# A change to a kernel

A Trainium2 kernel in Tile for eight cores. Each change is traced through the code before it is run; then its result is given, and at the end why.

## The inputs

From the reference program:

~~~python
kernel_name = 'mk_adaln_ffn_d2_seqx_r8_968af3'
~~~

The reference program's inputs, by name, type and shape, before any split over the cores:

~~~text
x: bfloat16 [32, 128, 128]
cond_512: bfloat16 [32, 64]
L0_cond_weight: bfloat16 [128, 128]
L0_cond_bias: bfloat16 [128]
L0_cond_affine_w: bfloat16 [128, 64]
L0_cond_affine_b: bfloat16 [128]
L0_ffn_Wg: bfloat16 [128, 8]
L0_ffn_W1: bfloat16 [8, 128, 176]
L0_ffn_W2: bfloat16 [8, 128, 176]
L0_ffn_W3: bfloat16 [8, 176, 128]
L0_ffn_Ws1: bfloat16 [128, 352]
L0_ffn_Ws2: bfloat16 [128, 352]
L0_ffn_Ws3: bfloat16 [352, 128]
L1_cond_down_project: bfloat16 [128, 32]
L1_cond_down_gamma: bfloat16 [64, 32]
L1_cond_down_beta: bfloat16 [64, 32]
L1_cond_up_project: bfloat16 [32, 128]
L1_cond_up_gamma: bfloat16 [64, 128]
L1_cond_up_beta: bfloat16 [64, 128]
L1_ffn_ln1_g: bfloat16 [128]
L1_ffn_ln1_b: bfloat16 [128]
L1_ffn_w_qkv: bfloat16 [128, 384]
L1_ffn_b_qkv: bfloat16 [384]
L1_ffn_w_o: bfloat16 [128, 128]
L1_ffn_b_o: bfloat16 [128]
L1_ffn_ln2_g: bfloat16 [128]
L1_ffn_ln2_b: bfloat16 [128]
L1_ffn_gate_w: bfloat16 [128, 8]
L1_ffn_gate_b: bfloat16 [8]
L1_ffn_W1: bfloat16 [8, 128, 512]
L1_ffn_b1: bfloat16 [8, 512]
L1_ffn_W2: bfloat16 [8, 512, 128]
L1_ffn_b2: bfloat16 [8, 128]
~~~

## The kernel

This version passes the check below.

~~~python
import functools
import numpy as np
import ml_dtypes
from contextlib import ExitStack
from concourse import bass, mybir
from concourse.libnrt import (TRN2_NUM_CORES_PER_NODE, PhysicalAddress, get_dma_mask_from_physical,
                              logical_to_physical_core_id)
F32 = mybir.dt.float32
BF16 = mybir.dt.bfloat16
ALU = mybir.AluOpType
ACT = mybir.ActivationFunctionType
AX = mybir.AxisListType
ALL = ("core_a", "core_b", "hbm")
def input_shard_spec():
    return {"x": (ALL, None, None), "cond_512": (ALL, None)}
def _const_table():
    p = np.arange(128)
    ident = np.eye(128, dtype=np.float32)
    fold = np.eye(128, dtype=np.float32)
    fold[127, :] = -1.0
    ejc = np.stack([np.where(p % 32 == 8 * j, -1.0, 0.0) for j in range(4)], axis=1)
    mask = np.stack([((p % 32) // 8 == j).astype(np.float32) for j in range(4)], axis=1)
    sel = np.zeros((128, 128), np.float32)
    for e in range(8):
        sel[e, 16 * e:16 * e + 16] = 1.0 / 16.0
    unit = np.zeros((128, 128), np.float32)
    unit[0, 127] = 1.0
    return (ident.astype(ml_dtypes.bfloat16),
            np.concatenate([fold, ejc, mask, sel, unit], axis=1).astype(ml_dtypes.bfloat16))
@functools.cache
def _phys(node_id_4):
    return [logical_to_physical_core_id(lg, node_id_4, trn_type="TRN2") for lg in range(TRN2_NUM_CORES_PER_NODE)]
def send_to_first(tc, cc, sem, every, mine):
    for arm in tc.SwitchCoreId([mybir.EngineType.Pool]):
        rank = arm.logical % 8
        phys = _phys(arm.node_id_4)
        first = (arm.logical - rank) % TRN2_NUM_CORES_PER_NODE
        dst = phys[first]
        pa = PhysicalAddress.from_phys(dst)
        cc.remote_dma(every[:, rank, :], mine, remote_sem=sem, pid=pa.pnc, routing_id=pa.rid,
                      dma_engine_mask=get_dma_mask_from_physical(phys[first + rank], dst))
        if rank == 0:
            total = sum(get_dma_mask_from_physical(phys[first + r], dst).bit_count() for r in range(8))
            cc.wait_inc(sem, total, acquire=[every])
def drain(*gens):
    for g in gens:
        for _ in g:
            pass
def weave(a, b, na=1, nb=1):
    live = [a, b]
    while live:
        for g, n in ((a, na), (b, nb)):
            if g in live:
                for _ in range(n):
                    if next(g, StopIteration) is StopIteration:
                        live.remove(g)
                        break
def kernel(tc, ins, outs):
    nc = tc.nc
    V, S, G, T, Y = nc.vector, nc.scalar, nc.gpsimd, nc.tensor, nc.sync
    out = outs[0]
    itab, ctab = [nc.inline_tensor(a, name=n) for a, n in zip(_const_table(), ("itab", "ctab"))]
    with ExitStack() as es:
        P1 = es.enter_context(tc.tile_pool(name="persist", bufs=1))
        W = es.enter_context(tc.tile_pool(name="work", bufs=2))
        H3 = es.enter_context(tc.tile_pool(name="hid", bufs=4))
        PA = es.enter_context(tc.tile_pool(name="psab", bufs=2, space=bass.MemoryType.PSUM))
        PM = es.enter_context(tc.tile_pool(name="psm", bufs=3, space=bass.MemoryType.PSUM))
        PS = es.enter_context(tc.tile_pool(name="pst", bufs=2, space=bass.MemoryType.PSUM))
        PC = es.enter_context(tc.tile_pool(name="psacc", bufs=1, space=bass.MemoryType.PSUM))
        def pt(name, shape, dt=BF16):
            return P1.tile(shape, dt, name=name)
        def wt(name, shape, dt=BF16):
            return W.tile(shape, dt, name=name, tag=name)
        def psa(shape=(128, 2, 256)):
            return PA.tile(list(shape), F32, name="ab", tag="ab")
        def psm(shape, dt=F32):
            return PM.tile(shape, dt, name="m", tag="m")
        def pss(shape, dt=F32):
            return PS.tile(shape, dt, name="t", tag="t")
        def row(name):
            return ins[name].rearrange("(o c) -> o c", o=1)
        def col(name):
            return ins[name].rearrange("(c o) -> c o", o=1)
        accs = PC.tile([128, 2, 256], F32, name="accs")
        identt = pt("identt", [128, 128])
        consts = pt("consts", [128, 392])
        cond = pt("cond", [4, 64])
        aw = pt("aw", [128, 64])
        wc = pt("wc", [128, 128])
        xtok = pt("xtok", [128, 4, 128])
        cA = pt("cA", [128, 2])
        cB = pt("cB", [128, 8])
        wg = pt("wg", [128, 8])
        ws1 = pt("ws1", [128, 384])
        ws2 = pt("ws2", [128, 384])
        ws3 = pt("ws3", [128, 3, 128])
        w1a = pt("w1a", [128, 8, 176])
        w2a = pt("w2a", [128, 8, 176])
        w3 = pt("w3", [128, 11, 128])
        dp = pt("dp", [128, 32])
        up = pt("up", [32, 128])
        gb = pt("gb", [64, 320])
        wqkv = pt("wqkv", [128, 384])
        wo = pt("wo", [128, 128])
        bo_row = pt("bo_row", [1, 128])
        gw = pt("gw", [128, 8])
        grow = pt("grow", [1, 8])
        m1 = pt("m1", [128, 8, 512])
        m2 = pt("m2", [128, 32, 128])
        b1r = pt("b1r", [1, 4096])
        b2 = pt("b2", [8, 128])
        Y.dma_start(out=cond[:], in_=ins["cond_512"][:, :])
        S.dma_start(out=aw[:], in_=ins["L0_cond_affine_w"][:, :])
        Y.dma_start(out=identt[:], in_=itab[:, :])
        S.dma_start(out=wc[:], in_=ins["L0_cond_weight"][:, :])
        G.dma_start(out=cA[:, 0:1], in_=col("L0_cond_affine_b"))
        G.dma_start(out=cA[:, 1:2], in_=col("L0_cond_bias"))
        xv = ins["x"].rearrange("s l c -> l s c")
        for h in range(2):
            Y.dma_start(out=xtok[:, 2 * h:2 * h + 2, :], in_=xv[:, 2 * h:2 * h + 2, :])
        Y.dma_start(out=ws1[:, 0:352], in_=ins["L0_ffn_Ws1"][:, :])
        Y.dma_start(out=ws2[:, 0:352], in_=ins["L0_ffn_Ws2"][:, :])
        for h in range(2):
            for w, n in ((w1a, "L0_ffn_W1"), (w2a, "L0_ffn_W2")):
                Y.dma_start(out=w[:, 4 * h:4 * h + 4, :], in_=ins[n][4 * h:4 * h + 4].rearrange("e c h -> c e h"))
        G.dma_start(out=wg[:], in_=ins["L0_ffn_Wg"][:, :])
        G.dma_start(out=gb[:, 0:32], in_=ins["L1_cond_down_gamma"][:, :])
        G.dma_start(out=gb[:, 32:64], in_=ins["L1_cond_down_beta"][:, :])
        G.dma_start(out=gb[:, 64:192], in_=ins["L1_cond_up_gamma"][:, :])
        Y.dma_start(out=ws3[:, 0:2, :], in_=ins["L0_ffn_Ws3"][0:256, :].rearrange("(c p) k -> p c k", p=128))
        Y.dma_start(out=ws3[0:96, 2, :], in_=ins["L0_ffn_Ws3"][256:352, :])
        Y.dma_start(out=w3[:], in_=ins["L0_ffn_W3"].rearrange("e h k -> (e h) k").rearrange("(p c) k -> p c k", c=11))
        Y.dma_start(out=consts[:], in_=ctab[:, :])
        Y.dma_start(out=wqkv[:], in_=ins["L1_ffn_w_qkv"][:, :])
        Y.dma_start(out=wo[:], in_=ins["L1_ffn_w_o"][:, :])
        ident = identt[:]
        fold = consts[:, 0:128]
        ejc = consts[:, 128:132]
        sel8 = consts[0:8, 136:264]
        unit = consts[0:1, 264:392]
        zeros = pt("zeros", [128, 128])
        V.memset(zeros[:], 0.0)
        warm = pt("warm", [128, 2], F32)
        S.activation(warm[:], zeros[:, 0:2], ACT.Silu)
        nhalf = pt("nhalf", [128, 4], F32)
        V.memset(nhalf[:], -0.5)
        ones1 = pt("ones1", [1, 128])
        V.memset(ones1[:], 1.0)
        V.memset(ws1[:, 352:384], 0.0)
        V.memset(ws2[:, 352:384], 0.0)
        V.memset(ws3[96:128, 2, :], 0.0)
        with tc.high_priority(offset=-3000):
            for _ in range(60):
                T.matmul(accs[:, 0, 0:128], zeros[:], zeros[:], start=True, stop=True)
        tr_ps = psm([128, 2, 128], BF16)
        T.transpose(tr_ps[0:64, 1, 0:4], cond[:], ident[0:4, 0:4])
        T.transpose(tr_ps[0:64, 0, :], aw[:], ident)
        wc_ps = psm([128, 128], BF16)
        T.transpose(wc_ps[:], wc[:], ident)
        awT = pt("awT", [64, 128])
        condT = pt("condT", [64, 4])
        wT = pt("wT", [128, 128])
        wT2 = pt("wT2", [128, 128], F32)
        V.tensor_copy(condT[:], tr_ps[0:64, 1, 0:4])
        V.tensor_copy(awT[:], tr_ps[0:64, 0, :])
        S.activation(wT2[:], wc_ps[:], ACT.Square)
        cAf = pt("cAf", [128, 2], F32)
        V.tensor_copy(cAf[:], cA[:])
        st_ps = pss([128, 8])
        T.matmul(st_ps[:, 0:4], awT[:], condT[:], start=True, stop=True)
        sT = pt("sT", [128, 4], F32)
        V.tensor_scalar(sT[:], st_ps[:, 0:4], 0.125, cAf[:, 0:1], ALU.mult, ALU.add)
        s2 = pt("s2", [128, 4], F32)
        V.tensor_tensor(s2[:], sT[:], sT[:], ALU.mult)
        V.tensor_copy(wT[:], wc_ps[:])
        d_ps = pss([128, 8])
        T.matmul(d_ps[:, 0:4], wT2[:], s2[:], start=True, stop=True)
        dd = pt("dd", [128, 4], F32)
        V.tensor_scalar(dd[:], d_ps[:, 0:4], 1e-8, None, ALU.add)
        dco = pt("dco", [128, 4], F32)
        G.tensor_tensor(dco[:], dd[:], nhalf[:], ALU.pow)
        G.dma_start(out=gb[:, 192:320], in_=ins["L1_cond_up_beta"][:, :])
        G.dma_start(out=dp[:], in_=ins["L1_cond_down_project"][:, :])
        G.dma_start(out=up[:], in_=ins["L1_cond_up_project"][:, :])
        for i, n in enumerate(["L1_ffn_ln1_g", "L1_ffn_ln1_b", "L1_ffn_ln2_g", "L1_ffn_ln2_b"]):
            G.dma_start(out=cB[:, i:i + 1], in_=col(n))
        G.dma_start(out=cB[:, 4:7], in_=ins["L1_ffn_b_qkv"].rearrange("(k c) -> c k", k=3))
        G.dma_start(out=bo_row[:], in_=row("L1_ffn_b_o"))
        G.dma_start(out=gw[:], in_=ins["L1_ffn_gate_w"][:, :])
        G.dma_start(out=grow[:], in_=row("L1_ffn_gate_b"))
        Y.dma_start(out=m1[:], in_=ins["L1_ffn_W1"].rearrange("e c h -> c e h"))
        Y.dma_start(out=b1r[:], in_=ins["L1_ffn_b1"].rearrange("e f -> (e f)").rearrange("(o f) -> o f", o=1))
        Y.dma_start(out=b2[:], in_=ins["L1_ffn_b2"][:, :])
        for h in range(2):
            Y.dma_start(out=m2[:, 16 * h:16 * h + 16, :],
                        in_=ins["L1_ffn_W2"][4 * h:4 * h + 4].rearrange("e f k -> (e f) k").rearrange("(c p) k -> p c k", p=128))
        weff = pt("weff", [128, 4, 128])
        for b in range(4):
            V.tensor_scalar(weff[:, b, :], wT[:], sT[:, b:b + 1], None, ALU.mult)
        xT = pt("xT", [128, 512])
        yf = pt("yf", [128, 512], F32)
        yT = pt("yT", [128, 512])
        for h in range(2):
            hs = slice(h * 256, h * 256 + 256)
            x_ps = psm([128, 256], BF16)
            for t in range(2):
                T.transpose(x_ps[:, t * 128:(t + 1) * 128], xtok[:, 2 * h + t, :], ident)
            S.copy(xT[:, hs], x_ps[:])
        for h in range(2):
            hs = slice(h * 256, h * 256 + 256)
            y_ps = psm([128, 256])
            for t in range(2):
                b = 2 * h + t
                sl = slice(b * 128, (b + 1) * 128)
                T.matmul(y_ps[:, t * 128:(t + 1) * 128], weff[:, b, :], xT[:, sl], start=True, stop=True)
            for t in range(2):
                b = 2 * h + t
                sl = slice(b * 128, (b + 1) * 128)
                if t == 0:
                    V.tensor_scalar(yf[:, sl], y_ps[:, 0:128], dco[:, b:b + 1], cAf[:, 1:2], ALU.mult, ALU.add)
                else:
                    S.activation(yf[:, sl], y_ps[:, 128:256], ACT.Identity, bias=cAf[:, 1:2], scale=dco[:, b:b + 1])
            V.tensor_scalar(yT[:, hs], yf[:, hs], 256.0, -256.0, ALU.min, ALU.max)
        w1p = pt("w1p", [128, 11, 128])
        w2p = pt("w2p", [128, 11, 128])
        def permute(h):
            for eng, dst, src in ((S.copy, w1p, w1a), (V.tensor_copy, w2p, w2a)):
                eng(dst[:, :, 64 * h:64 * h + 64],
                    src[:].rearrange("q e h -> q (e h)").rearrange("q (p c) -> q c p", c=11)[:, :, 64 * h:64 * h + 64])
        wd = pt("wd", [128, 4, 32])
        wu = pt("wu", [32, 4, 128])
        bor = pt("bor", [1, 128])
        zb = pt("zb", [128, 128])
        m1p = pt("m1p", [128, 8, 512])
        cBf = pt("cBf", [128, 8], F32)
        maskf = pt("maskf", [128, 4], F32)
        foldg = pt("foldg", [128, 128])
        g1c, b1c, g2c, b2c, bqc, bkc, bvc = [cBf[:, i:i + 1] for i in range(7)]
        def cond1():
            G.tensor_copy(cBf[:, 0:7], cB[:, 0:7])
            G.tensor_copy(maskf[:], consts[:, 132:136])
            dn_ps = pss([128, 4, 64])
            for b in range(4):
                T.matmul(dn_ps[:, b, :], condT[:, b:b + 1].broadcast_to([64, 128]), gb[:, 0:64], start=True, stop=True)
            dn = pt("dn", [128, 4, 64], F32)
            S.copy(dn[:], dn_ps[:])
            wdt = pt("wdt", [128, 4, 32], F32)
            G.tensor_tensor(wdt[:], dn[:, :, 0:32], dp[:].unsqueeze(1).broadcast_to([128, 4, 32]), ALU.mult)
            G.tensor_tensor(wd[:], wdt[:], dn[:, :, 32:64], ALU.add)
            yield
            us = pt("us", [32, 4, 256], F32)
            wut = pt("wut", [32, 4, 128], F32)
            for q in range(2):
                up_ps = psm([32, 2, 256])
                for i in range(2):
                    b = 2 * q + i
                    T.matmul(up_ps[:, i, :], condT[:, b:b + 1].broadcast_to([64, 32]), gb[:, 64:320], start=True, stop=True)
                bs = slice(2 * q, 2 * q + 2)
                S.copy(us[:, bs, :], up_ps[:])
                G.tensor_tensor(wut[:, bs, :], us[:, bs, 0:128], up[:].unsqueeze(1).broadcast_to([32, 2, 128]), ALU.mult)
                G.tensor_tensor(wu[:, bs, :], wut[:, bs, :], us[:, bs, 128:256], ALU.add)
                yield
            bo_ps = pss([1, 128])
            T.matmul(bo_ps[:], cB[:, 6:7], wo[:], start=True, stop=True)
            V.tensor_tensor(bor[:], bo_ps[:], bo_row[:], ALU.add)
            yield
        def fold1():
            G.tensor_scalar(foldg[:], fold, g2c, None, ALU.mult)
            G.tensor_copy(foldg[:, 127:128], cB[:, 3:4])
            for e in range(8):
                f_ps = psa((128, 512))
                T.matmul(f_ps[:], foldg[:], m1[:, e, :], start=True, stop=False)
                T.matmul(f_ps[:], unit, b1r[:, 512 * e:512 * e + 512], start=False, stop=True)
                S.copy(m1p[:, e, :], f_ps[:])
                yield
            z_ps = pss([128, 128])
            T.matmul(z_ps[:], sel8, b2[:], start=True, stop=True)
            S.copy(zb[:], z_ps[:])
            yield
        vaugs, mexps, nts = [], [], []
        for h in range(2):
            va = pt(f"vaug{h}", [128, 2, 16, 9])
            G.memset(va[:, :, :, 8:9], 1.0)
            me = pt(f"mexp{h}", [128, 2, 128])
            G.memset(me[:], 0.0)
            n2 = pt(f"n2{h}", [128, 2, 128])
            n2p = pt(f"n2p{h}", [128, 2, 128])
            G.memset(n2p[:], 1.0)
            vaugs.append(va)
            mexps.append(me)
            nts.append((n2, n2p))
        def gates(src, wmat, brow, box):
            lg_ps = pss([128, 2, 8])
            for t in range(2):
                T.matmul(lg_ps[:, t, :], src[:, t * 128:(t + 1) * 128], wmat, start=True, stop=brow is None)
                if brow is not None:
                    T.matmul(lg_ps[:, t, :], ones1[:], brow, start=False, stop=True)
            lg = wt("lg", [128, 2, 8], F32)
            V.tensor_copy(lg[:], lg_ps[:])
            mx = wt("mx", [128, 2, 8], F32)
            for t in range(2):
                V.max(mx[:, t, :], lg[:, t, :])
            df = wt("df", [128, 2], F32)
            V.tensor_tensor(df[:], mx[:, :, 0], mx[:, :, 1], ALU.subtract)
            th = wt("th", [128, 2], F32)
            S.activation(th[:], df[:], ACT.Tanh, scale=0.5)
            yield
            ga = wt("ga", [128, 2, 8], F32)
            gc = wt("gc", [128, 2, 8], F32)
            V.tensor_tensor(ga[:], lg[:], mx[:, :, 1:2].broadcast_to([128, 2, 8]), ALU.is_ge)
            V.tensor_tensor(gc[:], lg[:], mx[:, :, 0:1].broadcast_to([128, 2, 8]), ALU.is_ge)
            wl = wt("wl", [128, 2], F32)
            V.tensor_scalar(wl[:], th[:], -0.5, 0.5, ALU.mult, ALU.add)
            V.tensor_tensor(gc[:], gc[:], th[:].unsqueeze(2).broadcast_to([128, 2, 8]), ALU.mult)
            V.tensor_tensor(ga[:], ga[:], wl[:].unsqueeze(2).broadcast_to([128, 2, 8]), ALU.mult)
            ge = wt("ge", [128, 2, 128])
            V.tensor_tensor(ge[:].rearrange("p t (e r) -> p t e r", r=16),
                            ga[:].unsqueeze(3).broadcast_to([128, 2, 8, 16]),
                            gc[:].unsqueeze(3).broadcast_to([128, 2, 8, 16]), ALU.add)
            g_ps = pss([128, 256], BF16)
            for t in range(2):
                T.transpose(g_ps[:, t * 128:(t + 1) * 128], ge[:, t, :], ident)
            gt = wt("G", [128, 256])
            V.tensor_copy(gt[:], g_ps[:])
            box.append(gt)
            yield
        PAIRS = [(11, 12), (13, 0), (1, 2), (3, 4), (5, 6), (7, 8), (9, 10)]
        def ffn0(h, gbox, box):
            ts = slice(h * 256, (h + 1) * 256)
            y = yT[:, ts]
            acc = accs[:, h, :]
            def wts(c):
                if c < 11:
                    return w1p[:, c, :], w2p[:, c, :], w3[:, c, :]
                q = c - 11
                return ws1[:, 128 * q:128 * q + 128], ws2[:, 128 * q:128 * q + 128], ws3[:, q, :]
            def down(pair, hd):
                for i, c in enumerate(pair):
                    T.matmul(acc, wts(c)[2], hd[:, i, :], start=(c == 11 and h == 0), stop=(c == 10),
                             skip_group_check=True)
            late = None
            for k, pair in enumerate(PAIRS):
                pa = psa()
                pb = psm([128, 2, 256])
                for i, c in enumerate(pair):
                    T.matmul(pa[:, i, :], wts(c)[0], y, start=True, stop=True)
                for i, c in enumerate(pair):
                    T.matmul(pb[:, i, :], wts(c)[1], y, start=True, stop=True)
                sa = H3.tile([128, 2, 256], BF16, name="sa", tag="sa")
                hd = H3.tile([128, 2, 256], BF16, name="hd", tag="hd")
                S.activation(sa[:], pa[:], ACT.Silu)
                V.tensor_tensor(hd[:], sa[:], pb[:], ALU.mult)
                if late:
                    down(*late)
                i0 = 0 if pair[0] < 11 else 1
                if pair[1] < 11:
                    g0 = gbox[0]
                    V.tensor_tensor(hd[:, i0:2, :], hd[:, i0:2, :],
                                    g0[:].unsqueeze(1).broadcast_to([128, 2 - i0, 256]), ALU.mult)
                late = (pair, hd)
                yield
            down(*late)
            x1 = wt("x1", [128, 256])
            V.tensor_tensor(x1[:], acc, xT[:, ts], ALU.add)
            box.append(x1)
            yield
        def stats(src, nm):
            st = wt(nm + "st", [128, 2, 6], F32)
            mv = wt(nm + "mv", [128, 2, 2], F32)
            for t in range(2):
                V.bn_stats(st[:, t, :], src[:, t, :])
            for t in range(2):
                V.bn_aggr(mv[:, t, :], st[:, t, :])
            ve = wt(nm + "ve", [128, 2], F32)
            V.tensor_scalar(ve[:], mv[:, :, 1], 1e-5, None, ALU.add)
            rs = wt(nm + "rs", [128, 2], F32)
            G.tensor_tensor(rs[:], ve[:], nhalf[:, 0:2], ALU.pow)
            return mv, rs
        def attn_pre(h, x1, box):
            va, me = vaugs[h], mexps[h]
            dn = pss([32, 256])
            for t in range(2):
                T.matmul(dn[:, t * 128:(t + 1) * 128], wd[:, 2 * h + t, :], x1[:, t * 128:(t + 1) * 128], start=True, stop=True)
            act = wt("act", [32, 256])
            S.activation(act[:], dn[:], ACT.Relu)
            yield
            x2p = pss([128, 2, 128])
            for t in range(2):
                T.matmul(x2p[:, t, :], x1[:, t * 128:(t + 1) * 128], ident, start=True, stop=False)
                T.matmul(x2p[:, t, :], act[:, t * 128:(t + 1) * 128], wu[:, 2 * h + t, :], start=False, stop=True)
            x2 = wt("x2", [128, 2, 128], F32)
            S.copy(x2[:], x2p[:])
            mv, rs = stats(x2p, "l1")
            yield
            n = wt("n1", [128, 2, 128])
            for t in range(2):
                V.tensor_scalar(n[:, t, :], x2[:, t, :], mv[:, t, 0:1], rs[:, t:t + 1], ALU.subtract, ALU.mult)
            n_ps = pss([128, 256], BF16)
            for t in range(2):
                T.transpose(n_ps[:, t * 128:(t + 1) * 128], n[:, t, :], ident)
            hT = wt("hT", [128, 256])
            V.tensor_scalar(hT[:], n_ps[:], g1c, b1c, ALU.mult, ALU.add)
            yield
            qp = psm([128, 256])
            T.matmul(qp[:], wqkv[:, 0:128], hT[:], start=True, stop=True)
            kp = psm([128, 256])
            T.matmul(kp[:], wqkv[:, 128:256], hT[:], start=True, stop=True)
            vp = pss([128, 2, 128])
            for t in range(2):
                T.matmul(vp[:, t, :], hT[:, t * 128:(t + 1) * 128], wqkv[:, 256:384], start=True, stop=True)
            qb = wt("qb", [128, 2, 128])
            V.tensor_scalar(qb[:].rearrange("p s q -> p (s q)"), qp[:], bqc, None, ALU.add)
            kb = wt("kb", [128, 2, 128])
            S.activation(kb[:].rearrange("p s q -> p (s q)"), kp[:], ACT.Identity, bias=bkc)
            S.copy(va[:, :, :, 0:8], vp[:].rearrange("p s (h d) -> p s h d", d=8))
            qm = wt("qm", [128, 2, 4, 128])
            for j in range(4):
                V.tensor_scalar(qm[:, :, j, :], qb[:], maskf[:, j:j + 1], None, ALU.mult)
            yield
            for s in range(2):
                for gp in range(2):
                    sb = [psm([128, 4, 128]) for _ in range(2)]
                    for j in range(4):
                        for i in range(2):
                            r = slice(64 * gp + 32 * i, 64 * gp + 32 * i + 32)
                            T.matmul(sb[i][:, j, :], qm[r, s, j, :], kb[r, s, :], start=True, stop=True)
                    for i in range(2):
                        g = 2 * gp + i
                        V.reduce_max(me[:, s, :].rearrange("p (h d) -> p h d", d=8)[:, 4 * g:4 * g + 4, 0],
                                     sb[i][:], axis=AX.X)
                    yield
            box.append((x2, qm, kb))
        def attn_post(h, box, res):
            va, me = vaugs[h], mexps[h]
            x2, qm, kb = box[0]
            x3 = wt("x3", [128, 2, 128], F32)
            PTs = []
            for s in range(2):
                mt_ps = pss([128, 128], BF16)
                T.transpose(mt_ps[:], me[:, s, :], ident)
                mt = wt("mt", [128, 128])
                S.copy(mt[:], mt_ps[:])
                PT = wt("PT", [128, 4, 4, 128])
                PTs.append(PT)
                for gp in range(2):
                    rr = [slice(64 * gp + 32 * i, 64 * gp + 32 * i + 32) for i in range(2)]
                    sp = [psm([128, 4, 128]) for _ in range(2)]
                    for i in range(2):
                        T.matmul(sp[i][:].rearrange("p j q -> p (j q)"), kb[rr[i], s, :],
                                 qm[rr[i], s, :, :].rearrange("p j q -> p (j q)"), start=True, stop=False,
                                 skip_group_check=True)
                    for j in range(4):
                        for i in range(2):
                            T.matmul(sp[i][:, j, :], ejc[rr[i], j:j + 1].broadcast_to([32, 128]), mt[rr[i], :],
                                     start=False, stop=(j == 3), skip_group_check=True)
                    for i in range(2):
                        S.activation(PT[:, 2 * gp + i, :, :], sp[i][:], ACT.Exp, scale=float(1.0 / np.sqrt(8.0)))
                    yield
            for s in range(2):
                PT = PTs[s]
                op = pss([128, 16, 9])
                for hh in range(16):
                    T.matmul(op[:, hh, :], PT[:, hh // 4, hh % 4, :], va[:, s, hh, :], start=True, stop=True)
                rc = wt("rc", [128, 16], F32)
                V.reciprocal(rc[:], op[:, :, 8])
                ob = wt("ob", [128, 16, 8])
                V.tensor_tensor(ob[:], op[:, :, 0:8], rc[:].unsqueeze(2).broadcast_to([128, 16, 8]), ALU.mult)
                yield
                ot_ps = pss([128, 128], BF16)
                T.transpose(ot_ps[:], ob[:].rearrange("p h d -> p (h d)"), ident)
                oT = wt("oT", [128, 128])
                S.copy(oT[:], ot_ps[:])
                x3p = pss([128, 128])
                T.matmul(x3p[:], ones1[:], bor[:], start=True, stop=False)
                T.matmul(x3p[:], oT[:], wo[:], start=False, stop=True)
                V.tensor_tensor(x3[:, s, :], x3p[:], x2[:, s, :], ALU.add)
                yield
            mv, rs = stats(x3, "l2")
            n2, n2p = nts[h]
            for t in range(2):
                V.tensor_scalar(n2[:, t, :], x3[:, t, :], mv[:, t, 0:1], rs[:, t:t + 1], ALU.subtract, ALU.mult)
            G.tensor_copy(n2p[:, :, 0:127], n2[:, :, 0:127])
            yield
            n_ps = pss([128, 256], BF16)
            for t in range(2):
                T.transpose(n_ps[:, t * 128:(t + 1) * 128], n2[:, t, :], ident)
            h2T = wt("h2T", [128, 256])
            V.tensor_scalar(h2T[:], n_ps[:], g2c, b2c, ALU.mult, ALU.add)
            p_ps = pss([128, 256], BF16)
            for t in range(2):
                T.transpose(p_ps[:, t * 128:(t + 1) * 128], n2p[:, t, :], ident)
            nT = wt("nT", [128, 256])
            S.copy(nT[:], p_ps[:])
            yield
            gbox = []
            yield from gates(h2T, gw[:], grow[:], gbox)
            res.append((x3, nT, gbox[0]))
        def moe(h, x1, res, mines):
            x3, nT, g1 = res[0]
            acc = accs[:, h, :].rearrange("p (t c) -> p t c", t=2)
            for t in range(2):
                sl = slice(t * 128, (t + 1) * 128)
                T.matmul(acc[:, t, :], x1[:, sl], ident, start=(t == 0 and h == 0), stop=False, skip_group_check=True)
                T.matmul(acc[:, t, :], g1[:, sl], zb[:], start=False, stop=False, skip_group_check=True)
            late = []
            def down(c0, hd):
                for t in range(2):
                    for i in range(2):
                        T.matmul(acc[:, t, :], hd[:, i, t * 128:(t + 1) * 128], m2[:, c0 + i, :], start=False,
                                 stop=(c0 + i == 31), skip_group_check=True)
            for e in range(8):
                gps = pss([128, 256])
                T.matmul(gps[:], ident[:, 16 * e:16 * e + 1].broadcast_to([128, 128]), g1[:], start=True, stop=True)
                xe = H3.tile([128, 256], BF16, name="xe", tag="xe")
                V.tensor_tensor(xe[:], nT[:], gps[:], ALU.mult)
                for q in range(2):
                    k = 2 * e + q
                    u = psa() if h == 0 or k % 2 else psm([128, 2, 256])
                    for i in range(2):
                        c = 2 * q + i
                        T.matmul(u[:, i, :], m1p[:, e, 128 * c:128 * c + 128], xe[:], start=True, stop=True)
                    hd = H3.tile([128, 2, 256], BF16, name="mh", tag="mh")
                    if k % 4 == 3 if h == 0 else k % 8 in (2, 5, 7):
                        V.tensor_scalar(hd[:], u[:], 0.0, None, ALU.max)
                    else:
                        S.activation(hd[:], u[:], ACT.Relu)
                    if len(late) >= 2:
                        down(*late.pop(0))
                    late.append((4 * e + 2 * q, hd))
                yield
            for one in late:
                down(*one)
            for t in range(2):
                V.tensor_tensor(mines[:, t, :], acc[:, t, :], x3[:, t, :], ALU.add)
            yield
        everyA = pt("everyA", [128, 8, 256])
        everyB = [pt(f"everyB{s}", [128, 8, 128]) for s in range(2)]
        for e in (everyA, *everyB):
            G.memset(e[:], 0.0)
        mineA = pt("mineA", [128, 2, 128])
        mineB = pt("mineB", [128, 2, 128])
        ov = out.rearrange("(r q s) l c -> q s l r c", r=8, q=2)
        with tc.collective(replica_groups=[list(range(8))], shared_outs=[e[:] for e in (everyA, *everyB)], sems=3) as cc:
            g0a, g0b, x1a, x1b = [], [], [], []
            fa, fb = ffn0(0, g0a, x1a), ffn0(1, g0b, x1b)
            permute(0)
            next(fa)
            next(fb)
            permute(1)
            weave(gates(yT[:, 0:256], wg[:], None, g0a), gates(yT[:, 256:512], wg[:], None, g0b))
            weave(fa, cond1())
            ba, bb, ra, rb = [], [], [], []
            drain(attn_pre(0, x1a[0], ba), fb)
            weave(attn_post(0, ba, ra), attn_pre(1, x1b[0], bb))
            drain(attn_post(1, bb, rb), fold1())
            drain(moe(0, x1a[0], ra, mineA))
            send_to_first(tc, cc, cc.sems[0], everyA[:], mineA[:].rearrange("p s c -> p (s c)"))
            ev = everyA[:].rearrange("p r (s c) -> p r s c", s=2)
            for s in range(2):
                Y.dma_start(out=ov[0, s], in_=ev[:, :, s, :])
            drain(moe(1, x1b[0], rb, mineB))
            for s in range(2):
                send_to_first(tc, cc, cc.sems[1 + s], everyB[s][:], mineB[:, s, :])
                (Y if s == 0 else S).dma_start(out=ov[1, s], in_=everyB[s][:])
~~~

## The check

Each version is built for the chip and then run in the instruction-level simulator with its race detector on. The run must end, and the outputs must be finite and agree with the reference within bounds. A version can fail by a data race, a semaphore race, a deadlock, NaN or inf, wrong values, a read of memory that it has not written, or a refusal by the build. The simulator fills memory that was never written with NaN and refuses most reads of bytes that still belong to an earlier tile. Tile gives a tile its slot at its first write; tiles of one tag take their slots in the order in which the code first writes them, while other ready work may be reordered; a deadlock over slots is found when the kernel is built.

## Change 1, to the kernel above

~~~diff
--- before.py
+++ after.py
@@ -42,6 +42,10 @@
         if rank == 0:
             total = sum(get_dma_mask_from_physical(phys[first + r], dst).bit_count() for r in range(8))
             cc.wait_inc(sem, total, acquire=[every])
+def after(tc, inst, prev):
+    tc.add_manual_dep(inst.ins, prev.ins.name,
+                      mybir.DependencyInfo(mybir.DependencyClass.NoSync, mybir.DependencyReason.DATA),
+                      reason="queue order")
 def drain(*gens):
     for g in gens:
         for _ in g:
@@ -220,14 +224,17 @@
                 if t == 0:
                     V.tensor_scalar(yf[:, sl], y_ps[:, 0:128], dco[:, b:b + 1], cAf[:, 1:2], ALU.mult, ALU.add)
                 else:
-                    S.activation(yf[:, sl], y_ps[:, 128:256], ACT.Identity, bias=cAf[:, 1:2], scale=dco[:, b:b + 1])
-            V.tensor_scalar(yT[:, hs], yf[:, hs], 256.0, -256.0, ALU.min, ALU.max)
+                    yact = S.activation(yf[:, sl], y_ps[:, 128:256], ACT.Identity, bias=cAf[:, 1:2],
+                                        scale=dco[:, b:b + 1])
+            ylast = V.tensor_scalar(yT[:, hs], yf[:, hs], 256.0, -256.0, ALU.min, ALU.max)
         w1p = pt("w1p", [128, 11, 128])
         w2p = pt("w2p", [128, 11, 128])
         def permute(h):
-            for eng, dst, src in ((S.copy, w1p, w1a), (V.tensor_copy, w2p, w2a)):
-                eng(dst[:, :, 64 * h:64 * h + 64],
-                    src[:].rearrange("q e h -> q (e h)").rearrange("q (p c) -> q c p", c=11)[:, :, 64 * h:64 * h + 64])
+            for eng, dst, src, prev in ((S.copy, w1p, w1a, yact), (V.tensor_copy, w2p, w2a, ylast)):
+                inst = eng(dst[:, :, 64 * h:64 * h + 64],
+                           src[:].rearrange("q e h -> q (e h)").rearrange("q (p c) -> q c p", c=11)[:, :, 64 * h:64 * h + 64])
+                if h == 1:
+                    after(tc, inst, prev)
         wd = pt("wd", [128, 4, 32])
         wu = pt("wu", [32, 4, 128])
         bor = pt("bor", [1, 128])
@@ -296,8 +303,7 @@
                 T.matmul(lg_ps[:, t, :], src[:, t * 128:(t + 1) * 128], wmat, start=True, stop=brow is None)
                 if brow is not None:
                     T.matmul(lg_ps[:, t, :], ones1[:], brow, start=False, stop=True)
-            lg = wt("lg", [128, 2, 8], F32)
-            V.tensor_copy(lg[:], lg_ps[:])
+            lg = lg_ps
             mx = wt("mx", [128, 2, 8], F32)
             for t in range(2):
                 V.max(mx[:, t, :], lg[:, t, :])
@@ -325,6 +331,7 @@
             V.tensor_copy(gt[:], g_ps[:])
             box.append(gt)
             yield
+        last_silu = [None]
         PAIRS = [(11, 12), (13, 0), (1, 2), (3, 4), (5, 6), (7, 8), (9, 10)]
         def ffn0(h, gbox, box):
             ts = slice(h * 256, (h + 1) * 256)
@@ -342,22 +349,22 @@
             late = None
             for k, pair in enumerate(PAIRS):
                 pa = psa()
-                pb = psm([128, 2, 256])
+                pb = psm([128, 2, 256]) if h == 0 else psa()
                 for i, c in enumerate(pair):
                     T.matmul(pa[:, i, :], wts(c)[0], y, start=True, stop=True)
                 for i, c in enumerate(pair):
                     T.matmul(pb[:, i, :], wts(c)[1], y, start=True, stop=True)
                 sa = H3.tile([128, 2, 256], BF16, name="sa", tag="sa")
                 hd = H3.tile([128, 2, 256], BF16, name="hd", tag="hd")
-                S.activation(sa[:], pa[:], ACT.Silu)
+                last_silu[0] = S.activation(sa[:], pa[:], ACT.Silu)
                 V.tensor_tensor(hd[:], sa[:], pb[:], ALU.mult)
                 if late:
                     down(*late)
                 i0 = 0 if pair[0] < 11 else 1
                 if pair[1] < 11:
                     g0 = gbox[0]
-                    V.tensor_tensor(hd[:, i0:2, :], hd[:, i0:2, :],
-                                    g0[:].unsqueeze(1).broadcast_to([128, 2 - i0, 256]), ALU.mult)
+                    (G if h == 1 and k % 2 == 0 else V).tensor_tensor(
+                        hd[:, i0:2, :], hd[:, i0:2, :], g0[:].unsqueeze(1).broadcast_to([128, 2 - i0, 256]), ALU.mult)
                 late = (pair, hd)
                 yield
             down(*late)
@@ -377,88 +384,82 @@
             rs = wt(nm + "rs", [128, 2], F32)
             G.tensor_tensor(rs[:], ve[:], nhalf[:, 0:2], ALU.pow)
             return mv, rs
-        def attn_pre(h, x1, box):
-            va, me = vaugs[h], mexps[h]
-            dn = pss([32, 256])
-            for t in range(2):
-                T.matmul(dn[:, t * 128:(t + 1) * 128], wd[:, 2 * h + t, :], x1[:, t * 128:(t + 1) * 128], start=True, stop=True)
-            act = wt("act", [32, 256])
-            S.activation(act[:], dn[:], ACT.Relu)
-            yield
-            x2p = pss([128, 2, 128])
-            for t in range(2):
-                T.matmul(x2p[:, t, :], x1[:, t * 128:(t + 1) * 128], ident, start=True, stop=False)
-                T.matmul(x2p[:, t, :], act[:, t * 128:(t + 1) * 128], wu[:, 2 * h + t, :], start=False, stop=True)
-            x2 = wt("x2", [128, 2, 128], F32)
-            S.copy(x2[:], x2p[:])
-            mv, rs = stats(x2p, "l1")
-            yield
-            n = wt("n1", [128, 2, 128])
-            for t in range(2):
-                V.tensor_scalar(n[:, t, :], x2[:, t, :], mv[:, t, 0:1], rs[:, t:t + 1], ALU.subtract, ALU.mult)
-            n_ps = pss([128, 256], BF16)
-            for t in range(2):
-                T.transpose(n_ps[:, t * 128:(t + 1) * 128], n[:, t, :], ident)
-            hT = wt("hT", [128, 256])
-            V.tensor_scalar(hT[:], n_ps[:], g1c, b1c, ALU.mult, ALU.add)
-            yield
-            qp = psm([128, 256])
-            T.matmul(qp[:], wqkv[:, 0:128], hT[:], start=True, stop=True)
-            kp = psm([128, 256])
-            T.matmul(kp[:], wqkv[:, 128:256], hT[:], start=True, stop=True)
-            vp = pss([128, 2, 128])
-            for t in range(2):
-                T.matmul(vp[:, t, :], hT[:, t * 128:(t + 1) * 128], wqkv[:, 256:384], start=True, stop=True)
-            qb = wt("qb", [128, 2, 128])
-            V.tensor_scalar(qb[:].rearrange("p s q -> p (s q)"), qp[:], bqc, None, ALU.add)
-            kb = wt("kb", [128, 2, 128])
-            S.activation(kb[:].rearrange("p s q -> p (s q)"), kp[:], ACT.Identity, bias=bkc)
-            S.copy(va[:, :, :, 0:8], vp[:].rearrange("p s (h d) -> p s h d", d=8))
-            qm = wt("qm", [128, 2, 4, 128])
-            for j in range(4):
-                V.tensor_scalar(qm[:, :, j, :], qb[:], maskf[:, j:j + 1], None, ALU.mult)
-            yield
-            for s in range(2):
-                for gp in range(2):
-                    sb = [psm([128, 4, 128]) for _ in range(2)]
-                    for j in range(4):
-                        for i in range(2):
-                            r = slice(64 * gp + 32 * i, 64 * gp + 32 * i + 32)
-                            T.matmul(sb[i][:, j, :], qm[r, s, j, :], kb[r, s, :], start=True, stop=True)
+        SC = float(1.0 / np.sqrt(8.0))
+        class Attn:
+            def __init__(self, h, x1):
+                self.h, self.x1 = h, x1
+                self.va, self.me = vaugs[h], mexps[h]
+                self.x3 = wt("x3", [128, 2, 128], F32)
+                self.PT, self.mt = {}, {}
+            def pre(self):
+                h, x1, va = self.h, self.x1, self.va
+                dn = pss([32, 256])
+                for t in range(2):
+                    T.matmul(dn[:, t * 128:(t + 1) * 128], wd[:, 2 * h + t, :], x1[:, t * 128:(t + 1) * 128], start=True, stop=True)
+                act = wt("act", [32, 256])
+                S.activation(act[:], dn[:], ACT.Relu)
+                x2p = pss([128, 2, 128])
+                for t in range(2):
+                    T.matmul(x2p[:, t, :], x1[:, t * 128:(t + 1) * 128], ident, start=(t == 0), stop=False, skip_group_check=True)
+                for t in range(2):
+                    T.matmul(x2p[:, t, :], act[:, t * 128:(t + 1) * 128], wu[:, 2 * h + t, :], start=False, stop=True,
+                             skip_group_check=True)
+                mv, rs = stats(x2p, "l1")
+                x2 = self.x2 = wt("x2", [128, 2, 128], F32)
+                S.copy(x2[:], x2p[:])
+                n = wt("n1", [128, 2, 128])
+                for t in range(2):
+                    V.tensor_scalar(n[:, t, :], x2[:, t, :], mv[:, t, 0:1], rs[:, t:t + 1], ALU.subtract, ALU.mult)
+                n_ps = pss([128, 256], BF16)
+                for t in range(2):
+                    T.transpose(n_ps[:, t * 128:(t + 1) * 128], n[:, t, :], ident)
+                hT = wt("hT", [128, 256])
+                V.tensor_scalar(hT[:], n_ps[:], g1c, b1c, ALU.mult, ALU.add)
+                qp = psm([128, 256])
+                T.matmul(qp[:], wqkv[:, 0:128], hT[:], start=True, stop=True)
+                kp = psm([128, 256])
+                T.matmul(kp[:], wqkv[:, 128:256], hT[:], start=True, stop=True)
+                vp = pss([128, 2, 128])
+                for t in range(2):
+                    T.matmul(vp[:, t, :], hT[:, t * 128:(t + 1) * 128], wqkv[:, 256:384], start=True, stop=True)
+                qb = wt("qb", [128, 2, 128])
+                V.tensor_scalar(qb[:].rearrange("p s q -> p (s q)"), qp[:], bqc, None, ALU.add)
+                kb = self.kb = wt("kb", [128, 2, 128])
+                S.activation(kb[:].rearrange("p s q -> p (s q)"), kp[:], ACT.Identity, bias=bkc)
+                S.copy(va[:, :, :, 0:8], vp[:].rearrange("p s (h d) -> p s h d", d=8))
+                qm = self.qm = wt("qm", [128, 2, 4, 128])
+                for j in range(4):
+                    V.tensor_scalar(qm[:, :, j, :], qb[:], maskf[:, j:j + 1], None, ALU.mult)
+            def score(self, s, g):
+                r = slice(32 * g, 32 * g + 32)
+                sb = psm([128, 4, 128])
+                for j in range(4):
+                    T.matmul(sb[:, j, :], self.qm[r, s, j, :], self.kb[r, s, :], start=True, stop=True)
+                V.reduce_max(self.me[:, s, :].rearrange("p (h d) -> p h d", d=8)[:, 4 * g:4 * g + 4, 0], sb[:], axis=AX.X)
+            def maxT(self, s):
+                mt_ps = pss([128, 128], BF16)
+                T.transpose(mt_ps[:], self.me[:, s, :], ident)
+                self.mt[s] = wt("mt", [128, 128])
+                S.copy(self.mt[s][:], mt_ps[:])
+                self.PT[s] = wt("PT", [128, 4, 4, 128])
+            def expT(self, s, gp):
+                kb, qm, mt = self.kb, self.qm, self.mt[s]
+                rr = [slice(64 * gp + 32 * i, 64 * gp + 32 * i + 32) for i in range(2)]
+                sp = [psm([128, 4, 128]) for _ in range(2)]
+                for i in range(2):
+                    T.matmul(sp[i][:].rearrange("p j q -> p (j q)"), kb[rr[i], s, :],
+                             qm[rr[i], s, :, :].rearrange("p j q -> p (j q)"), start=True, stop=False,
+                             skip_group_check=True)
+                for j in range(4):
                     for i in range(2):
-                        g = 2 * gp + i
-                        V.reduce_max(me[:, s, :].rearrange("p (h d) -> p h d", d=8)[:, 4 * g:4 * g + 4, 0],
-                                     sb[i][:], axis=AX.X)
-                    yield
-            box.append((x2, qm, kb))
-        def attn_post(h, box, res):
-            va, me = vaugs[h], mexps[h]
-            x2, qm, kb = box[0]
-            x3 = wt("x3", [128, 2, 128], F32)
-            PTs = []
-            for s in range(2):
-                mt_ps = pss([128, 128], BF16)
-                T.transpose(mt_ps[:], me[:, s, :], ident)
-                mt = wt("mt", [128, 128])
-                S.copy(mt[:], mt_ps[:])
-                PT = wt("PT", [128, 4, 4, 128])
-                PTs.append(PT)
-                for gp in range(2):
-                    rr = [slice(64 * gp + 32 * i, 64 * gp + 32 * i + 32) for i in range(2)]
-                    sp = [psm([128, 4, 128]) for _ in range(2)]
-                    for i in range(2):
-                        T.matmul(sp[i][:].rearrange("p j q -> p (j q)"), kb[rr[i], s, :],
-                                 qm[rr[i], s, :, :].rearrange("p j q -> p (j q)"), start=True, stop=False,
-                                 skip_group_check=True)
-                    for j in range(4):
-                        for i in range(2):
-                            T.matmul(sp[i][:, j, :], ejc[rr[i], j:j + 1].broadcast_to([32, 128]), mt[rr[i], :],
-                                     start=False, stop=(j == 3), skip_group_check=True)
-                    for i in range(2):
-                        S.activation(PT[:, 2 * gp + i, :, :], sp[i][:], ACT.Exp, scale=float(1.0 / np.sqrt(8.0)))
-                    yield
-            for s in range(2):
-                PT = PTs[s]
+                        T.matmul(sp[i][:, j, :], ejc[rr[i], j:j + 1].broadcast_to([32, 128]), mt[rr[i], :],
+                                 start=False, stop=(j == 3), skip_group_check=True)
+                for i in range(2):
+                    e = S.activation(self.PT[s][:, 2 * gp + i, :, :], sp[i][:], ACT.Exp, scale=SC)
+                    if self.h == 0 and s == 0:
+                        after(tc, e, last_silu[0])
+            def value(self, s):
+                PT, va = self.PT[s], self.va
                 op = pss([128, 16, 9])
                 for hh in range(16):
                     T.matmul(op[:, hh, :], PT[:, hh // 4, hh % 4, :], va[:, s, hh, :], start=True, stop=True)
@@ -466,7 +467,6 @@
                 V.reciprocal(rc[:], op[:, :, 8])
                 ob = wt("ob", [128, 16, 8])
                 V.tensor_tensor(ob[:], op[:, :, 0:8], rc[:].unsqueeze(2).broadcast_to([128, 16, 8]), ALU.mult)
-                yield
                 ot_ps = pss([128, 128], BF16)
                 T.transpose(ot_ps[:], ob[:].rearrange("p h d -> p (h d)"), ident)
                 oT = wt("oT", [128, 128])
@@ -474,30 +474,29 @@
                 x3p = pss([128, 128])
                 T.matmul(x3p[:], ones1[:], bor[:], start=True, stop=False)
                 T.matmul(x3p[:], oT[:], wo[:], start=False, stop=True)
-                V.tensor_tensor(x3[:, s, :], x3p[:], x2[:, s, :], ALU.add)
-                yield
-            mv, rs = stats(x3, "l2")
-            n2, n2p = nts[h]
-            for t in range(2):
-                V.tensor_scalar(n2[:, t, :], x3[:, t, :], mv[:, t, 0:1], rs[:, t:t + 1], ALU.subtract, ALU.mult)
-            G.tensor_copy(n2p[:, :, 0:127], n2[:, :, 0:127])
-            yield
-            n_ps = pss([128, 256], BF16)
-            for t in range(2):
-                T.transpose(n_ps[:, t * 128:(t + 1) * 128], n2[:, t, :], ident)
-            h2T = wt("h2T", [128, 256])
-            V.tensor_scalar(h2T[:], n_ps[:], g2c, b2c, ALU.mult, ALU.add)
-            p_ps = pss([128, 256], BF16)
-            for t in range(2):
-                T.transpose(p_ps[:, t * 128:(t + 1) * 128], n2p[:, t, :], ident)
-            nT = wt("nT", [128, 256])
-            S.copy(nT[:], p_ps[:])
-            yield
-            gbox = []
-            yield from gates(h2T, gw[:], grow[:], gbox)
-            res.append((x3, nT, gbox[0]))
-        def moe(h, x1, res, mines):
-            x3, nT, g1 = res[0]
+                V.tensor_tensor(self.x3[:, s, :], x3p[:], self.x2[:, s, :], ALU.add)
+            def post(self):
+                x3 = self.x3
+                mv, rs = stats(x3, "l2")
+                n2, n2p = nts[self.h]
+                for t in range(2):
+                    V.tensor_scalar(n2[:, t, :], x3[:, t, :], mv[:, t, 0:1], rs[:, t:t + 1], ALU.subtract, ALU.mult)
+                G.tensor_copy(n2p[:, :, 0:127], n2[:, :, 0:127])
+                n_ps = pss([128, 256], BF16)
+                for t in range(2):
+                    T.transpose(n_ps[:, t * 128:(t + 1) * 128], n2[:, t, :], ident)
+                h2T = wt("h2T", [128, 256])
+                V.tensor_scalar(h2T[:], n_ps[:], g2c, b2c, ALU.mult, ALU.add)
+                p_ps = pss([128, 256], BF16)
+                for t in range(2):
+                    T.transpose(p_ps[:, t * 128:(t + 1) * 128], n2p[:, t, :], ident)
+                self.nT = wt("nT", [128, 256])
+                S.copy(self.nT[:], p_ps[:])
+                gbox = []
+                drain(gates(h2T, gw[:], grow[:], gbox))
+                self.g1 = gbox[0]
+        def moe(h, at, mines):
+            x1, x3, nT, g1 = at.x1, at.x3, at.nT, at.g1
             acc = accs[:, h, :].rearrange("p (t c) -> p t c", t=2)
             for t in range(2):
                 sl = slice(t * 128, (t + 1) * 128)
@@ -510,7 +509,7 @@
                         T.matmul(acc[:, t, :], hd[:, i, t * 128:(t + 1) * 128], m2[:, c0 + i, :], start=False,
                                  stop=(c0 + i == 31), skip_group_check=True)
             for e in range(8):
-                gps = pss([128, 256])
+                gps = psa((128, 256))
                 T.matmul(gps[:], ident[:, 16 * e:16 * e + 1].broadcast_to([128, 128]), g1[:], start=True, stop=True)
                 xe = H3.tile([128, 256], BF16, name="xe", tag="xe")
                 V.tensor_tensor(xe[:], nT[:], gps[:], ALU.mult)
@@ -536,8 +535,6 @@
             yield
         everyA = pt("everyA", [128, 8, 256])
         everyB = [pt(f"everyB{s}", [128, 8, 128]) for s in range(2)]
-        for e in (everyA, *everyB):
-            G.memset(e[:], 0.0)
         mineA = pt("mineA", [128, 2, 128])
         mineB = pt("mineB", [128, 2, 128])
         ov = out.rearrange("(r q s) l c -> q s l r c", r=8, q=2)
@@ -548,18 +545,48 @@
             next(fa)
             next(fb)
             permute(1)
-            weave(gates(yT[:, 0:256], wg[:], None, g0a), gates(yT[:, 256:512], wg[:], None, g0b))
+            drain(gates(yT[:, 0:256], wg[:], None, g0a))
             weave(fa, cond1())
-            ba, bb, ra, rb = [], [], [], []
-            drain(attn_pre(0, x1a[0], ba), fb)
-            weave(attn_post(0, ba, ra), attn_pre(1, x1b[0], bb))
-            drain(attn_post(1, bb, rb), fold1())
-            drain(moe(0, x1a[0], ra, mineA))
+            drain(gates(yT[:, 256:512], wg[:], None, g0b))
+            A = Attn(0, x1a[0])
+            A.pre()
+            for g in range(4):
+                A.score(0, g)
+            drain(fb)
+            B = Attn(1, x1b[0])
+            A.maxT(0)
+            for gp in range(2):
+                A.expT(0, gp)
+                for i in range(2):
+                    A.score(1, 2 * gp + i)
+            B.pre()
+            A.value(0)
+            A.maxT(1)
+            for gp in range(2):
+                A.expT(1, gp)
+                for i in range(2):
+                    B.score(0, 2 * gp + i)
+            A.value(1)
+            B.maxT(0)
+            A.post()
+            for gp in range(2):
+                B.expT(0, gp)
+                for i in range(2):
+                    B.score(1, 2 * gp + i)
+            drain(fold1())
+            B.value(0)
+            B.maxT(1)
+            for gp in range(2):
+                B.expT(1, gp)
+            B.value(1)
+            B.post()
+            drain(moe(0, A, mineA))
             send_to_first(tc, cc, cc.sems[0], everyA[:], mineA[:].rearrange("p s c -> p (s c)"))
             ev = everyA[:].rearrange("p r (s c) -> p r s c", s=2)
             for s in range(2):
                 Y.dma_start(out=ov[0, s], in_=ev[:, :, s, :])
-            drain(moe(1, x1b[0], rb, mineB))
+            drain(moe(1, B, mineB))
             for s in range(2):
                 send_to_first(tc, cc, cc.sems[1 + s], everyB[s][:], mineB[:, s, :])
+            for s in range(2):
                 (Y if s == 0 else S).dma_start(out=ov[1, s], in_=everyB[s][:])
~~~

### Trace

1. The hunks in order.
- `after` helper: a NoSync edge between two instructions.
- `yact` and `ylast` are kept; `permute(1)` copies into `w1p` and `w2p` gain edges to them.
- `gates`: SBUF `lg` dropped, `lg = lg_ps` (tag "t", 2 banks).
- `last_silu`; `ffn0` with h=1 takes `pb` from tag "ab" (2 banks) instead of "m" (3 banks); the gate multiply for h=1 and even k moves to `G`.
- `attn_pre` and `attn_post` become class `Attn` with `pre`, `score`, `maxT`, `expT`, `value`, `post`; the `x2p` start flags change; the Exp of A, s=0 gets an edge.
- `moe` takes an `Attn`; `gps` moves from "t" to "ab".
- The memsets of `everyA` and `everyB` are removed.
- The driver is reordered; the last two output DMAs follow both sends.

2. Manual edges. `permute(1)` runs after the `yT` loop, so `yact` is the h=1 activation and `ylast` the h=1 clamp. S.copy follows an S instruction, V.tensor_copy a V one. In `expT`, the edge is added only for `self.h == 0 and s == 0`, after `drain(fb)`, so `last_silu[0]` is the Silu of fb at k=6. That Silu needs `pa` from "ab", `yT` and weights, none of which depends on A's Exp. Every edge points backwards in code, so no cycle arises.

3. `gates` from PSUM. `V.max` reads 8 fp32 values per partition from PSUM. The two `is_ge` operations have one PSUM input, `lg[:]`, and one SBUF input, `mx`; the Trainium skill permits at most one PSUM tensor input on VectorE. `lg_ps` now lives until the `gc` compare, and `g_ps` is first written after it by code order. Two "t" slots hold both. The max copied to `mx` is the same fp32 value, so the equality tests still hit. The calls are now drained one after the other, so four live "t" tiles never occur.

4. `ffn0`, h=1. `next(fa)` takes ab#1; `next(fb)` takes ab#2 for `pa` and ab#3 for `pb`. ab#3 waits for ab#1's Silu, which is earlier and needs nothing later. At k=1 of fb, two new "ab" tiles wait for the Silu and multiply of the previous pair, again earlier. `hd` of fb k=0 stays live while fa runs k=1..6: at most that one plus the late and current tile of fa, three of four slots. `G` multiplies `hd` by `g0`, both SBUF, at k=2, 4, 6; k=0 has `pair[1]` = 12 and skips it. `g0b` exists, since `drain(gates(yT[:, 256:512]...))` precedes `drain(fb)`.

5. The shared bank `accs`. fa's first `down` (c=11, h=0) starts and clears the whole bank; fb's first `down` has start False and overwrites clear bits in columns 256..511. fa still finishes before fb's second step. `moe(0)` starts once at t=0 after fb is done, and `moe(1)` finds its bits clear. Same-bank matmuls of one tile keep queue order.

6. `x2p`. Could t=1 with `start=(t == 0)` accumulate on old data? The t=0 identity matmul writes all four quadrants with the start flag, which clears the 2 KiB bank's bits; the t=1 matmul finds its columns clear and overwrites. The two `act` matmuls then add to set bits. The sums are unchanged. V statistics and S.copy both read that bank, and the bank tracker orders them.

7. `Attn` inputs. `score(s, g)` writes `me` heads 4g..4g+3. A.maxT(0) follows A.score(0, 0..3); A.maxT(1) follows A.score(1, 0..3), issued as `2 * gp + i` = 0,1,2,3; B.maxT(0) and B.maxT(1) likewise. `self.mt` and `self.PT` are set in `maxT` before `expT`; `self.kb`, `self.qm`, `self.x2` in `pre`; `self.nT` and `self.g1` in `post`, before `moe`. B is made after `x1b` is filled. `wu`, `wd` and `bor` come from `cond1`, drained with fa.

8. Slots in `Attn`. PT order is A0, A1, B0, B1 with two slots: A0's last reader, A.value(0), precedes B.maxT(0) in code, and A.value(1) precedes B.maxT(1). "m": `expT` holds two, a score one; each reader is earlier than the tile that needs its slot. "t" in `value`: `op`, `ot_ps`, `x3p`, with `op` finished at `ob`. "G" tiles: the first two finish in fa and fb before A.post and B.post. No slot deadlock. Each `sb` and `sp[i]` is written from one row group only, so no bank sees two row tiles at once.

9. `moe`: `gps` and each `u` for h=0 share two "ab" slots. `gps` is released by the `xe` multiply, which precedes the `u` matmuls; the Relu releases each `u`. Order is consistent.

10. The memsets. Who writes `everyA` now? The only remaining writer is `cc.remote_dma(every[:, rank, :], mine, ...)`, whose destination is `dst = phys[first]`. On rank 0 all eight slots r=0..7 arrive and `cc.wait_inc(sem, total, acquire=[every])` waits for them: 8 × 256 columns are complete. On ranks 1..7 nothing is sent to the local `everyA`.

11. Does a rank other than 0 read it? `Y.dma_start(out=ov[0, s], in_=ev[:, :, s, :])` stands outside the `SwitchCoreId` arms and has no rank condition, so all eight cores issue it. Before the change, `G.memset(e[:], 0.0)` made those reads zeros. Now rank 1 reads 128 partitions × 8 × 128 bf16 per s from bytes with no writer on that core. `everyA` is in the bufs=1 "persist" pool, the first one opened and held to the end, and no other tile there has its name, so no earlier tile wrote there either. The same holds for `everyB[0]` and `everyB[1]`. The bytes are the simulator's NaN fill, and the copy carries them to `out` on ranks 1..7.

12. Could those reads be harmless? The earlier zeros on ranks 1..7 cannot be the full result, so the comparison evidently rests on the first core. That removes the value comparison, not the read: the check names a read of unwritten memory as a failure. Whether `shared_outs` initialises anything is not printed. The new DMA order at the end is sound: rank 0 waits in each send, and each DMA reads an acquired tile.

13. Weighing. Slots, start flags, engine legality and edges close. The remaining fault is on every schedule: seven cores copy `everyA` and `everyB` to `out` with no local write after the memsets went. The forecast is a read of never-written memory, with NaN in those cores' outputs as the alternative way it shows; a pass is left only if non-first cores are not examined at all.

Verdict before the run: it reads memory that it has not written, or goes out of bounds (chance of passing: 36 in 100).

### Result

The version read memory that it had not written, or went out of bounds.

~~~text
concourse.bass_interp.WorkerFailure: Worker process crashed during simulation: 5 (exit code 1)
Worker 5 raised RuntimeError: Attempt to read data for sbuf tensor everyA_333 (id: 68) accessed memory that's uninitialized
~~~

## Trying a fix

Step 11 found this fault: worker 5 is a core whose `everyA` (message: `everyA_333`, id 68) had no writer. A repair must write all three receive tiles on every core before the collective; the removed memset lines do exactly that, `everyB` included.

~~~diff
--- before.py
+++ after.py
@@ -536,4 +536,6 @@
         everyA = pt("everyA", [128, 8, 256])
         everyB = [pt(f"everyB{s}", [128, 8, 128]) for s in range(2)]
+        for e in (everyA, *everyB):
+            G.memset(e[:], 0.0)
         mineA = pt("mineA", [128, 2, 128])
         mineB = pt("mineB", [128, 2, 128])
~~~

Every core again fills `everyA` and both `everyB` tiles before the collective opens, as in the passing kernel, so each output DMA reads written bytes. No tile or SBUF space is added. The risk left is a fault the first one hid: the values after the reordered attention, the Pool multiplies, or the later moe and sends. Nothing in the code points to one, so a pass is likely. Chance of passing: 90 in 100.

The patched version passed the check.

The run confirms that the patched version passes, so nothing else in the change stops it in the simulator; it was not run on a chip. The patch cures the unwritten reads and gives up one part of the change, the removal of the memsets. "A repair must write all three receive tiles on every core" is too strong: rank 0 receives all eight slices. No run tested the `everyB` part alone.

## Why change 1 failed

The deciding rule, no read of memory that was never written, comes from the check. Before the change, `G.memset(e[:], 0.0)` protected the output DMAs, which stand outside the arms of `send_to_first`: the bytes were defined zeros on ranks 1 to 7.

On a chip (not run) those cores would copy leftover SBUF bytes to `out`. Whether that harms depends on how the eight outputs are combined, which is not printed.

The trace in hindsight. Steps 10 and 11 decided it, by the right cause. False in step 10: "`cc.wait_inc(sem, total, acquire=[every])` waits for them", and in step 12: "rank 0 waits in each send". The call by default executes nothing; the later output DMA, which reads the acquired buffer, waits. False in step 11: "the copy carries them to `out`"; the read was refused first. Step 12's "the comparison evidently rests on the first core" was a guess; zeros would also suit a sum over cores. The result settles that `shared_outs` does not initialise `everyA`, and that other cores' reads are examined. The unwritten `everyB` reads were not reported; the patched version has memsets for them too. Step 4 also names the wrong holders, without effect: fa takes six "ab" tiles at k=1 to 6 between fb's k=0 and k=1, so fb's two tiles at k=1 wait for the Silus of fa's last steps, not for "the Silu and multiply of the previous pair"; that order holds from fb's k=2 on.

To carry over. When a change removes the memset of a receive buffer, check on each rank who writes it: if the sends go to one core but every core copies the buffer out, the other ranks read memory that was never written.
